# Hand-synchronised GNN layer: sorted-edge segment sum by one-hot matmuls, fused with pre-LayerNorm, a three-layer MLP and a residual, with a data-checked fast path and a dense fallback

A Trainium2 kernel in raw Bass, reviewed for correctness before it was run.

## The reference

~~~python
import numpy as np
import jax
import jax.numpy as jnp
def _softmax(x, axis=-1):
    return jax.nn.softmax(x, axis=axis)
def _gelu(x):
    return jax.nn.gelu(x, approximate=True)
def _silu(x):
    return jax.nn.silu(x)
def _sigmoid(x):
    return jax.nn.sigmoid(x)
def _layernorm(x, axis=-1, eps=1e-05):
    m = jnp.mean(x, axis=axis, keepdims=True)
    v = jnp.var(x, axis=axis, keepdims=True)
    return (x - m) / jnp.sqrt(v + eps)
def _scatter_add(tgt, idx, src, axis=0):
    return tgt.at[idx].add(src)
def _segment_sum(src, seg, n):
    return jax.ops.segment_sum(src, seg, n)
kernel_name = 'mk_gnn_preln_d1_gnn_r8_cd0185'
def setup_inputs(seed: int=0):
    np.random.seed(seed)
    _w = jnp.asarray
    def _rec_inputs():
        import jax
        import jax.numpy as jnp
        _gk = jax.random.key(seed)
        x = -0.0003713 + 1 * jax.random.normal(jax.random.fold_in(_gk, 1), (12500, 128), jnp.float32)
        src = jax.random.randint(jax.random.fold_in(_gk, 2), (200000,), 0, 12500, jnp.int32)
        dst = jax.random.randint(jax.random.fold_in(_gk, 3), (200000,), 0, 12500, jnp.int32)
        _o = jnp.argsort(dst, stable=True)
        src = src[_o]
        dst = dst[_o]
        edge_attr_128 = 5.93493e-05 + 1.00006 * jax.random.normal(jax.random.fold_in(_gk, 11), (200000, 128), jnp.float32)
        return (x, src, dst, edge_attr_128)
    x, src, dst, edge_attr_128 = _rec_inputs()
    def _L0_gnn_setup():
        import jax, jax.numpy as jnp
        import numpy as np
        N_NODES = 12500
        N_EDGES = 75000
        D_NODE = 128
        D_EDGE = 128
        HIDDEN = 128
        LN_EPS = 1e-05
        key = jax.random.key(seed)
        ks = jax.random.split(key, 12)
        x = jax.random.normal(ks[0], (N_NODES, D_NODE), dtype=jnp.float32)
        edge_index = jax.random.randint(ks[1], (2, N_EDGES), 0, N_NODES, dtype=jnp.int64)
        edge_attr = jax.random.normal(ks[2], (N_EDGES, D_EDGE), dtype=jnp.float32)
        in_dim = D_NODE + D_EDGE
        s1 = 1.0 / np.sqrt(in_dim)
        s2 = 1.0 / np.sqrt(HIDDEN)
        W1 = jax.random.uniform(ks[3], (in_dim, HIDDEN), minval=-s1, maxval=s1, dtype=jnp.float32)
        b1 = jax.random.uniform(ks[4], (HIDDEN,), minval=-s1, maxval=s1, dtype=jnp.float32)
        W2 = jax.random.uniform(ks[5], (HIDDEN, HIDDEN), minval=-s2, maxval=s2, dtype=jnp.float32)
        b2 = jax.random.uniform(ks[6], (HIDDEN,), minval=-s2, maxval=s2, dtype=jnp.float32)
        W3 = jax.random.uniform(ks[7], (HIDDEN, D_NODE), minval=-s2, maxval=s2, dtype=jnp.float32)
        b3 = jax.random.uniform(ks[8], (D_NODE,), minval=-s2, maxval=s2, dtype=jnp.float32)
        ln_w = jnp.ones((D_NODE,), dtype=jnp.float32)
        ln_b = jnp.zeros((D_NODE,), dtype=jnp.float32)
        return {'x': x, 'edge_index': edge_index, 'edge_attr': edge_attr, 'W1': W1, 'b1': b1, 'W2': W2, 'b2': b2, 'W3': W3, 'b3': b3, 'ln_w': ln_w, 'ln_b': ln_b}
    _L0_gnn_all = _L0_gnn_setup()
    _L0_gnn_in = {k: v for k, v in _L0_gnn_all.items() if k in ('W1', 'b1', 'W2', 'b2', 'W3', 'b3', 'ln_w', 'ln_b')}
    del _L0_gnn_all
    return {'x': x, 'src': src, 'dst': dst, 'edge_attr_128': edge_attr_128, 'L0_gnn_W1': _L0_gnn_in['W1'], 'L0_gnn_b1': _L0_gnn_in['b1'], 'L0_gnn_W2': _L0_gnn_in['W2'], 'L0_gnn_b2': _L0_gnn_in['b2'], 'L0_gnn_W3': _L0_gnn_in['W3'], 'L0_gnn_b3': _L0_gnn_in['b3'], 'L0_gnn_ln_w': _L0_gnn_in['ln_w'], 'L0_gnn_ln_b': _L0_gnn_in['ln_b']}
def reference(x, src, dst, edge_attr_128, L0_gnn_W1, L0_gnn_b1, L0_gnn_W2, L0_gnn_b2, L0_gnn_W3, L0_gnn_b3, L0_gnn_ln_w, L0_gnn_ln_b):
    import jax
    import jax.numpy as jnp
    def _L0_gnn_ref(x, edge_index, edge_attr, W1, b1, W2, b2, W3, b3, ln_w, ln_b):
        import jax, jax.numpy as jnp
        import numpy as np
        N_NODES = 12500
        N_EDGES = 75000
        D_NODE = 128
        D_EDGE = 128
        HIDDEN = 128
        LN_EPS = 1e-05
        col = edge_index[1]
        agg = jax.ops.segment_sum(edge_attr, col, num_segments=x.shape[0])
        h = jnp.concatenate([x, agg], axis=-1)
        h = jax.nn.relu(h @ W1 + b1)
        h = jax.nn.relu(h @ W2 + b2)
        h = h @ W3 + b3
        mu = jnp.mean(h, axis=-1, keepdims=True)
        var = jnp.mean(jnp.square(h - mu), axis=-1, keepdims=True)
        h = (h - mu) * jax.lax.rsqrt(var + LN_EPS) * ln_w + ln_b
        return h
    edge_index = jnp.stack([src, dst])
    h = jnp.maximum(_layernorm(x, axis=-1), 0.0)
    x = x + _L0_gnn_ref(h, edge_index, edge_attr_128, L0_gnn_W1, L0_gnn_b1, L0_gnn_W2, L0_gnn_b2, L0_gnn_W3, L0_gnn_b3, L0_gnn_ln_w, L0_gnn_ln_b)
    return x
_drawn_inputs = setup_inputs
def setup_inputs(seed=0):
    import zlib
    import numpy as np
    out = dict(_drawn_inputs(seed))
    spreads = {'L0_gnn_ln_w': (1.0, 0.2), 'L0_gnn_ln_b': (0.0, 0.1)}
    factors = {'L0_gnn_b1': 3.368}
    for name, (base, spread) in spreads.items():
        noise = np.random.default_rng([zlib.crc32(name.encode()), seed]).standard_normal(out[name].shape)
        drawn = base * np.exp(spread * noise) if base else spread * noise
        out[name] = jnp.asarray(drawn.astype(out[name].dtype))
    for name, factor in factors.items():
        out[name] = (out[name] * factor).astype(out[name].dtype)
    return out
~~~

## The kernel

A first version; none has passed the check yet.

The kernel exploits the sorted `dst`. Each 384-edge chunk is reduced by a 32-wide one-hot matmul, four chunks fill one PSUM bank by quadrant, and a placement matmul moves the partial sums into a transposed node aggregate at a run-time base. Node groups of 384 follow six quads behind, so LayerNorm, the MLP and the output normalisation overlap the edge stream on five engines ordered by explicit semaphores. A flag computed from `dst` proves the window assumptions; if they fail, every engine branches to a slower general path that scans all edges per 512-node window.

~~~python
from contextlib import ExitStack
import numpy as np
import concourse.bass as bass
from concourse import mybir
F32 = mybir.dt.float32
I32 = mybir.dt.int32
ALU = mybir.AluOpType
ACT = mybir.ActivationFunctionType
AX = mybir.AxisListType
P = 128
NODES, EDGES, D = 12500, 200000, 128
EPS = 1e-5
PER = 3
CHUNK = P * PER
WIN = 32
QC = P // WIN
QUAD = QC * CHUNK
QUADS = EDGES // QUAD
CHUNKS = QUADS * QC
TAIL0 = EDGES - CHUNK
DONE = CHUNKS * CHUNK - TAIL0
OCT = 2 * QC
GROUPS = NODES // CHUNK
LAST0 = NODES - CHUNK
ROWT = -(-(CHUNKS + 1) // P)
LROW = CHUNKS - (ROWT - 1) * P
NCOL = ROWT * P
RING = 8
SLACK = 192
NODES_PER_CHUNK = 24
BANK = 512
WINDOWS = -(-NODES // BANK)
AGG = WINDOWS * BANK
BLOCK = 12
BLOCKS = EDGES // (P * BLOCK)
REST = EDGES - BLOCKS * P * BLOCK
RP = 64
RC = REST // RP
TRIPLES = BLOCKS * BLOCK // 3 + 2
XC = 8
AHEAD = 6
HALVES = GROUPS - 1
def gnn_kernel(nc, x, dst, edges, w1, b1, w2, b2, w3, b3, lnw, lnb, out):
    assert GROUPS == 32 and QUADS == 4 * HALVES + AHEAD and RC * RP == REST
    with ExitStack() as ctx:
        def sb(name, shape, dt=F32):
            return ctx.enter_context(nc.sbuf_tensor(name, shape, dt))
        def sem(name):
            return ctx.enter_context(nc.semaphore(name))
        ring = sb("ring", [P, RING, QC * PER * D])
        agg = sb("agg", [P, AGG])
        xs = sb("xs", [P, (GROUPS + 1) * CHUNK])
        dst_i = sb("dst_i", [P, ROWT, CHUNK], I32)
        local = sb("local", [P, ROWT * CHUNK])
        local3 = local[:, :].rearrange("p (t k) -> p t k", t=ROWT)
        local_t = sb("local_t", [P, PER, NCOL])
        onehot = sb("onehot", [P, 2, OCT, PER, WIN])
        part = sb("part", [P, 2, D])
        place = sb("place", [P, 2, P])
        iota = sb("iota", [P, BANK])
        ident = sb("ident", [P, P])
        pidx = sb("pidx", [P, 1])
        widx = sb("widx", [P, 1])
        least = sb("least", [P, ROWT])
        turn = sb("turn", [P, ROWT])
        span = sb("span", [P, ROWT])
        least_row = sb("least_row", [1, NCOL])
        base_i = sb("base_i", [1, 3 + QUADS + 1 + 2], I32)
        row_at = sb("row_at", [P, QUADS + 1])
        rows_at = sb("rows_at", [P, AHEAD])
        excess = sb("excess", [P, 5])
        excess1 = sb("excess1", [P, 1])
        worst = sb("worst", [1, 1])
        flag_i = sb("flag_i", [1, 1], I32)
        signs = sb("signs", [1, 2, P])
        eps = sb("eps", [P, 1])
        w1x = sb("w1x", [P, P])
        w1a = sb("w1a", [P, P])
        w2s = sb("w2s", [P, P])
        w3s = sb("w3s", [P, P])
        b1s = sb("b1s", [P, 1])
        b2s = sb("b2s", [P, 1])
        b3s = sb("b3s", [P, D])
        lnws = sb("lnws", [P, D])
        lnbs = sb("lnbs", [P, D])
        x_stats = sb("x_stats", [P, PER, 6])
        x_mv = sb("x_mv", [P, PER, 2])
        x_std = sb("x_std", [P, PER])
        x_rstd = sb("x_rstd", [P, PER])
        x_shift = sb("x_shift", [P, PER])
        h = sb("h", [P, PER, D])
        h_t = sb("h_t", [P, CHUNK])
        hid1 = sb("hid1", [P, CHUNK])
        hid2 = sb("hid2", [P, PER, P])
        y = sb("y", [P, PER, D])
        z = sb("z", [P, PER, D])
        y_stats = sb("y_stats", [P, PER, 6])
        y_mv = sb("y_mv", [P, PER, 2])
        y_std = sb("y_std", [P, PER])
        y_rstd = sb("y_rstd", [P, PER])
        def bank(name):
            return ctx.enter_context(nc.psum_tensor(name, [P, BANK], F32))
        part_ps = [bank("part_ps0"), bank("part_ps1")]
        place_ps = [bank("place_ps0"), bank("place_ps1")]
        ht_ps, hid1_ps, hid2_ps, y_ps = bank("ht_ps"), bank("hid1_ps"), bank("hid2_ps"), bank("y_ps")
        dst_padded = sem("dst_padded")
        dst_loaded = sem("dst_loaded")
        x_loaded = [sem(f"x_loaded{c}") for c in range(5)]
        wts_loaded = sem("wts_loaded")
        iotas_ready = sem("iotas_ready")
        ident_ready = sem("ident_ready")
        agg_zeroed = sem("agg_zeroed")
        least_ready = sem("least_ready")
        local_ready = sem("local_ready")
        span_ready = sem("span_ready")
        least_t_done = sem("least_t_done")
        least_row_ready = sem("least_row_ready")
        local_t_done = sem("local_t_done")
        local_t_ready = sem("local_t_ready")
        tail_masked = sem("tail_masked")
        base_ready = sem("base_ready")
        row_at_done = sem("row_at_done")
        row_at_ready = sem("row_at_ready")
        excess_ready = sem("excess_ready")
        excess_t_done = sem("excess_t_done")
        worst_ready = sem("worst_ready")
        flag_ready = sem("flag_ready")
        edges_loaded = [sem(f"edges_loaded{k}") for k in range(RING)]
        onehot_ready = sem("onehot_ready")
        seg_done = sem("seg_done")
        part_copied = sem("part_copied")
        rows_ready = sem("rows_ready")
        place_ready = sem("place_ready")
        placed = sem("placed")
        added = sem("added")
        dve_went_on = sem("dve_went_on")
        pool_went_on = sem("pool_went_on")
        dst2_loaded = sem("dst2_loaded")
        dst2_ready = sem("dst2_ready")
        block_loaded = [sem("block_loaded0"), sem("block_loaded1")]
        rest_loaded = sem("rest_loaded")
        block_done = sem("block_done")
        dense_ready = sem("dense_ready")
        dense_used = sem("dense_used")
        zeros_ready = sem("zeros_ready")
        window_done = sem("window_done")
        window_free = sem("window_free")
        x_stats_done = sem("x_stats_done")
        x_mv_ready = sem("x_mv_ready")
        x_std_ready = sem("x_std_ready")
        x_rstd_done = sem("x_rstd_done")
        x_shift_ready = sem("x_shift_ready")
        h_ready = sem("h_ready")
        h_transposed = sem("h_transposed")
        ht_ready = sem("ht_ready")
        hid1_done = sem("hid1_done")
        hid1_ready = sem("hid1_ready")
        hid2_done = sem("hid2_done")
        hid2_ready = sem("hid2_ready")
        y_done = sem("y_done")
        y_evacuated = sem("y_evacuated")
        y_stats_done = sem("y_stats_done")
        y_mv_ready = sem("y_mv_ready")
        y_std_ready = sem("y_std_ready")
        y_rstd_done = sem("y_rstd_done")
        y_centered = sem("y_centered")
        x_biased = sem("x_biased")
        out_ready = sem("out_ready")
        stored = sem("stored")
        def quad_of_edges(q):
            return edges[bass.ds(q * QUAD, QUAD), :].rearrange("(s p j) f -> p s (j f)", p=P, j=PER)
        def ring_slot(k):
            return ring[:, k, :].rearrange("p (s e) -> p s e", s=QC)
        def group_rows(t, n0):
            return t[bass.ds(n0, CHUNK), :].rearrange("(p j) f -> p (j f)", j=PER)
        def xg(g, j=None):
            if j is None:
                return xs[:, bass.ds(g * CHUNK, CHUNK)]
            return xs[:, bass.ds(g * CHUNK + j * D, D)]
        def branch(eng, fast, general):
            eng.wait_ge(flag_ready, 1)
            fits = eng.value_load(flag_i[0:1, 0:1])
            with eng.If(fits != 0):
                fast()
            with eng.Else():
                general()
        with nc.Block() as block:
            @block.sync
            def _(sp):
                full = (ROWT - 1) * P
                sp.dma_start(dst_i[:, 0:ROWT - 1, :],
                             dst[0:full * CHUNK].rearrange("(t p k) -> p t k", p=P, k=CHUNK)).then_inc(dst_loaded, 16)
                sp.wait_ge(dst_padded, 1)
                sp.dma_start(dst_i[0:LROW, ROWT - 1, :],
                             dst[full * CHUNK:CHUNKS * CHUNK].rearrange("(p k) -> p k", k=CHUNK)).then_inc(dst_loaded, 16)
                sp.dma_start(dst_i[LROW:LROW + 1, ROWT - 1, :],
                             dst[TAIL0:EDGES].rearrange("(p k) -> p k", k=CHUNK)).then_inc(dst_loaded, 16)
                def load_x(c):
                    sp.dma_start(xs[:, c * XC * CHUNK:(c + 1) * XC * CHUNK].rearrange("p (g e) -> p g e", g=XC),
                                 x[c * XC * CHUNK:(c + 1) * XC * CHUNK, :].rearrange("(g p j) f -> p g (j f)", p=P, j=PER)
                                 ).then_inc(x_loaded[c], 16)
                load_x(0)
                for q in range(RING):
                    sp.dma_start(ring_slot(q), quad_of_edges(q)).then_inc(edges_loaded[q], 16)
                for c in range(1, 4):
                    load_x(c)
                sp.dma_start(xg(GROUPS), group_rows(x, LAST0)).then_inc(x_loaded[4], 16)
                def store(g):
                    sp.wait_ge(out_ready, g + 1)
                    sp.dma_start(group_rows(out, g * CHUNK), xg(g)).then_inc(stored, 16)
                def store_last():
                    sp.wait_ge(out_ready, GROUPS + 1)
                    sp.wait_ge(stored, 16 * GROUPS)
                    sp.dma_start(group_rows(out, LAST0), xg(GROUPS)).then_inc(stored, 16)
                    sp.wait_ge(stored, 16 * (GROUPS + 1))
                def reload(q, slot):
                    sp.wait_ge(seg_done, q - RING + 1)
                    sp.dma_start(ring_slot(slot), quad_of_edges(q)).then_inc(edges_loaded[slot], 16)
                def fast():
                    for q in range(RING, RING + AHEAD):
                        reload(q, q % RING)
                    def step(i, par):
                        for k in range(4):
                            reload(4 * i + RING + AHEAD + k, (4 * par + AHEAD + k) % RING)
                    with sp.Fori(0, (HALVES - 2) // 2) as t:
                        for par in range(2):
                            step(2 * t + par, par)
                            store(2 * t + par)
                    step(HALVES - 3, 0)
                    sp.wait_ge(seg_done, QUADS - RING + 1)
                    tail = QUADS % RING
                    sp.dma_start(ring[:, tail, 0:PER * D],
                                 edges[TAIL0:EDGES, :].rearrange("(p j) f -> p (j f)", j=PER)).then_inc(edges_loaded[tail], 16)
                    for g in range(HALVES - 3, GROUPS):
                        store(g)
                    store_last()
                def general():
                    d2 = dst_i[:, :, :].rearrange("p t k -> p (t k)")
                    sp.dma_start(d2[:, 0:BLOCKS * BLOCK].rearrange("p (b c) -> p b c", c=BLOCK),
                                 dst[0:BLOCKS * P * BLOCK].rearrange("(b p c) -> p b c", p=P, c=BLOCK)
                                 ).then_inc(dst2_loaded, 16)
                    sp.dma_start(d2[0:RP, BLOCKS * BLOCK:BLOCKS * BLOCK + RC],
                                 dst[EDGES - REST:EDGES].rearrange("(p c) -> p c", c=RC)).then_inc(dst2_loaded, 16)
                    for k in range(RING):
                        sp.wait_ge(edges_loaded[k], 16)
                    sp.dma_start(ring[0:RP, 4, 0:RC * D],
                                 edges[EDGES - REST:EDGES, :].rearrange("(p c) f -> p (c f)", c=RC)).then_inc(rest_loaded, 16)
                    with sp.Fori(0, WINDOWS) as w:
                        with sp.Fori(0, BLOCKS // 2) as b:
                            for par in range(2):
                                sp.wait_ge(block_done, w * BLOCKS + 2 * b + par + 1)
                                sp.dma_start(ring[:, par, :],
                                             edges[bass.ds((2 * b + par) * P * BLOCK, P * BLOCK), :]
                                             .rearrange("(p c) f -> p (c f)", c=BLOCK)).then_inc(block_loaded[par], 16)
                    with sp.Fori(0, GROUPS) as g:
                        store(g)
                    store_last()
                branch(sp, fast, general)
            @block.tensor
            def _(pe):
                pe.wait_ge(least_ready, 1)
                pe.wait_ge(ident_ready, 1)
                for t in range(ROWT):
                    row = part_ps[t // 4][0:1, (t % 4) * P:(t % 4 + 1) * P]
                    last = nc.tensor.matmul(row, least[:, t:t + 1], ident[:, :], start=True, stop=True)
                last.then_inc(least_t_done, 1)
                pe.wait_ge(local_ready, 1)
                banks = [ht_ps, hid1_ps, hid2_ps]
                for t in range(ROWT):
                    if t >= len(banks):
                        pe.wait_ge(local_t_ready, t - len(banks) + 1)
                    for j in range(PER):
                        last = nc.tensor.transpose(banks[t % 3][:, j * P:(j + 1) * P], local3[:, t, j::PER], ident[:, :])
                    last.then_inc(local_t_done, 1)
                pe.wait_ge(least_row_ready, 1)
                for s in range(QC):
                    o = place_ps[0][s * WIN:(s + 1) * WIN, 0:QUADS + 1]
                    nc.tensor.matmul(o, signs[0:1, 0, 0:WIN], least_row[0:1, s:s + 4 * QUADS + 1:QC], start=True, stop=False)
                    last = nc.tensor.matmul(o, signs[0:1, 1, 0:WIN], least_row[0:1, 0:4 * QUADS + 1:QC], start=False, stop=True)
                last.then_inc(row_at_done, 1)
                pe.wait_ge(excess_ready, 1)
                nc.tensor.matmul(place_ps[1][0:1, 0:P], excess1[:, 0:1], ident[:, :], start=True, stop=True).then_inc(excess_t_done, 1)
                def seg(q, par_q, load_count, oct_ready=None):
                    slot = par_q % RING
                    pe.wait_ge(edges_loaded[slot], load_count)
                    if oct_ready is not None:
                        pe.wait_ge(onehot_ready, oct_ready)
                    e = ring_slot(slot)
                    oct_par, first = (par_q // 2) % 2, (par_q % 2) * QC
                    for j in range(PER):
                        for s in range(QC):
                            last = nc.tensor.matmul(part_ps[par_q % 2][s * WIN:(s + 1) * WIN, 0:D],
                                                    onehot[:, oct_par, first + s, j, :],
                                                    e[:, s, j * D:(j + 1) * D], start=(j == 0), stop=(j == PER - 1))
                    last.then_inc(seg_done, 1)
                def put(q, par_q, rows=P, free=True):
                    pe.wait_ge(part_copied, q + 1)
                    pe.wait_ge(place_ready, q + 1)
                    if free:
                        pe.wait_ge(added, q - 1)
                    nc.tensor.matmul(place_ps[par_q % 2][:, 0:P], part[0:rows, par_q % 2, :], place[0:rows, par_q % 2, :],
                                     start=True, stop=True).then_inc(placed, 1)
                def transpose_h(g):
                    pe.wait_ge(h_ready, g + 1)
                    for j in range(PER):
                        last = nc.tensor.transpose(ht_ps[:, j * P:(j + 1) * P], h[:, j, :], ident[:, :])
                    last.then_inc(h_transposed, 1)
                def layer1(g, n0, sums=None):
                    pe.wait_ge(ht_ready, g + 1)
                    if sums is not None:
                        pe.wait_ge(added, sums)
                    nc.tensor.matmul(hid1_ps[:, 0:CHUNK], w1x[:, :], h_t[:, :], start=True, stop=False)
                    nc.tensor.matmul(hid1_ps[:, 0:CHUNK], w1a[:, :], agg[:, bass.ds(n0, CHUNK)],
                                     start=False, stop=True).then_inc(hid1_done, 1)
                def layer2(g):
                    pe.wait_ge(hid1_ready, g + 1)
                    nc.tensor.matmul(hid2_ps[:, 0:CHUNK], w2s[:, :], hid1[:, :], start=True, stop=True).then_inc(hid2_done, 1)
                def layer3(g):
                    pe.wait_ge(hid2_ready, g + 1)
                    pe.wait_ge(y_evacuated, g)
                    for j in range(PER):
                        last = nc.tensor.matmul(y_ps[:, j * D:(j + 1) * D], hid2[:, j, :], w3s[:, :], start=True, stop=True)
                    last.then_inc(y_done, 1)
                def fast():
                    pe.wait_ge(wts_loaded, 9 * 16)
                    for q in range(AHEAD):
                        seg(q, q, 16, q // 2 + 1)
                        if q >= 1:
                            put(q - 1, q - 1, free=q >= 3)
                    def step(i, t, par):
                        for k, work in enumerate((lambda: transpose_h(i), lambda: layer1(i, i * CHUNK, 4 * i + AHEAD),
                                                  lambda: layer2(i), lambda: layer3(i))):
                            turn_q = 4 * par + AHEAD + k
                            q = 4 * i + AHEAD + k
                            seg(q, turn_q, 16 * (t + turn_q // RING + 1),
                                2 * i + AHEAD // 2 + k // 2 + 1 if k % 2 == 0 else None)
                            put(q - 1, turn_q - 1)
                            work()
                    with pe.Fori(0, HALVES // 2) as t:
                        for par in range(2):
                            step(2 * t + par, t, par)
                    step(HALVES - 1, HALVES // 2, 0)
                    slot = QUADS % RING
                    pe.wait_ge(onehot_ready, QUADS // 2 + 1)
                    pe.wait_ge(edges_loaded[slot], 16 * (QUADS // RING + 1))
                    for j in range(PER):
                        last = nc.tensor.matmul(part_ps[QUADS % 2][0:WIN, 0:D], onehot[:, (QUADS // 2) % 2, 0, j, :],
                                                ring[:, slot, j * D:(j + 1) * D], start=(j == 0), stop=(j == PER - 1))
                    last.then_inc(seg_done, 1)
                    put(QUADS - 1, QUADS - 1)
                    transpose_h(GROUPS - 1)
                    put(QUADS, QUADS, rows=WIN)
                    layer1(GROUPS - 1, (GROUPS - 1) * CHUNK, QUADS)
                    transpose_h(GROUPS)
                    layer2(GROUPS - 1)
                    layer1(GROUPS, LAST0, QUADS + 1)
                    layer3(GROUPS - 1)
                    layer2(GROUPS)
                    layer3(GROUPS)
                def general():
                    pe.wait_ge(wts_loaded, 9 * 16)
                    pe.wait_ge(zeros_ready, 1)
                    pe.wait_ge(rest_loaded, 16)
                    acc = part_ps[0]
                    def triple(lhs, n, par, count, stop=False):
                        pe.wait_ge(dense_ready, count)
                        for c in range(n):
                            rows = lhs(c).shape[0]
                            last = nc.tensor.matmul(acc[:, :], lhs(c), ring[0:rows, 2 + par, c * BANK:(c + 1) * BANK],
                                                    start=False, stop=stop and c == n - 1)
                        last.then_inc(dense_used, 1)
                        return last
                    with pe.Fori(0, WINDOWS) as w:
                        pe.wait_ge(window_free, w + 1)
                        nc.tensor.matmul(acc[:, :], place[:, 0, :], iota[:, :], start=True, stop=False)
                        with pe.Fori(0, BLOCKS // 2) as b:
                            for par in range(2):
                                pe.wait_ge(block_loaded[par], w * (8 * BLOCKS) + b * 16 + 16)
                                for k in range(BLOCK // 3):
                                    triple(lambda c: ring[:, par, (3 * k + c) * D:(3 * k + c + 1) * D], 3, k % 2,
                                           w * TRIPLES + b * (2 * BLOCK // 3) + par * (BLOCK // 3) + k + 1)
                                nc.tensor.matmul(place_ps[0][0:1, 0:1], ident[:, 0:1], ident[:, 0:1],
                                                 start=True, stop=True).then_inc(block_done, 1)
                        triple(lambda c: ring[0:RP, 4, c * D:(c + 1) * D], 3, 0, w * TRIPLES + TRIPLES - 1)
                        triple(lambda c: ring[0:RP, 4, (3 + c) * D:(4 + c) * D], RC - 3, 1, w * TRIPLES + TRIPLES, stop=True)
                        nc.tensor.matmul(place_ps[0][0:1, 0:1], ident[:, 0:1], ident[:, 0:1],
                                         start=True, stop=True).then_inc(window_done, 1)
                    pe.wait_ge(window_free, WINDOWS + 1)
                    def group(g, n0):
                        transpose_h(g)
                        layer1(g, n0)
                        layer2(g)
                        layer3(g)
                    with pe.Fori(0, GROUPS) as g:
                        group(g, g * CHUNK)
                    group(GROUPS, LAST0)
                branch(pe, fast, general)
            @block.scalar
            def _(act):
                for t, a in ((w1x, w1[0:P, :]), (w1a, w1[P:2 * P, :]), (w2s, w2), (w3s, w3),
                             (b1s, b1.rearrange("(p o) -> p o", o=1)), (b2s, b2.rearrange("(p o) -> p o", o=1)),
                             (b3s, b3.rearrange("(o f) -> o f", o=1).to_broadcast([P, D])),
                             (lnws, lnw.rearrange("(o f) -> o f", o=1).to_broadcast([P, D])),
                             (lnbs, lnb.rearrange("(o f) -> o f", o=1).to_broadcast([P, D]))):
                    act.dma_start(t[:, :], a).then_inc(wts_loaded, 16)
                act.wait_ge(least_t_done, 1)
                nc.scalar.activation(least_row[0:1, 0:4 * P], part_ps[0][0:1, :], ACT.Copy)
                nc.scalar.activation(least_row[0:1, 4 * P:NCOL], part_ps[1][0:1, 0:NCOL - 4 * P], ACT.Copy).then_inc(least_row_ready, 1)
                banks = [ht_ps, hid1_ps, hid2_ps]
                for t in range(ROWT):
                    act.wait_ge(local_t_done, t + 1)
                    nc.scalar.activation(local_t[:, :, t * P:(t + 1) * P],
                                         banks[t % 3][:, 0:CHUNK].rearrange("p (j s) -> p j s", j=PER), ACT.Copy
                                         ).then_inc(local_t_ready, 1)
                def copy_part(q, par_q, rows=P):
                    act.wait_ge(seg_done, q + 1)
                    nc.scalar.activation(part[0:rows, par_q % 2, :], part_ps[par_q % 2][0:rows, 0:D], ACT.Copy
                                         ).then_inc(part_copied, 1)
                def x_sqrt(g):
                    act.wait_ge(x_mv_ready, g + 1)
                    nc.scalar.activation(x_std[:, :], x_mv[:, :, 1], ACT.Sqrt, bias=eps[:, 0:1]).then_inc(x_std_ready, 1)
                def normalise(g):
                    act.wait_ge(x_shift_ready, g + 1)
                    for j in range(PER):
                        last = nc.scalar.activation(h[:, j, :], xg(g, j), ACT.Relu, bias=x_shift[:, j:j + 1], scale=x_rstd[:, j:j + 1])
                    last.then_inc(h_ready, 1)
                def copy_ht(g):
                    act.wait_ge(h_transposed, g + 1)
                    nc.scalar.activation(h_t[:, :].rearrange("f (p j) -> f j p", j=PER),
                                         ht_ps[:, 0:CHUNK].rearrange("f (j p) -> f j p", j=PER), ACT.Copy).then_inc(ht_ready, 1)
                def relu1(g):
                    act.wait_ge(hid1_done, g + 1)
                    nc.scalar.activation(hid1[:, :], hid1_ps[:, 0:CHUNK], ACT.Relu, bias=b1s[:, 0:1]).then_inc(hid1_ready, 1)
                def relu2(g):
                    act.wait_ge(hid2_done, g + 1)
                    nc.scalar.activation(hid2[:, :, :], hid2_ps[:, 0:CHUNK].rearrange("f (p j) -> f j p", j=PER), ACT.Relu,
                                         bias=b2s[:, 0:1]).then_inc(hid2_ready, 1)
                def y_sqrt(g):
                    act.wait_ge(y_mv_ready, g + 1)
                    nc.scalar.activation(y_std[:, :], y_mv[:, :, 1], ACT.Sqrt, bias=eps[:, 0:1]).then_inc(y_std_ready, 1)
                def fast():
                    act.wait_ge(wts_loaded, 9 * 16)
                    x_sqrt(0)
                    normalise(0)
                    for q in range(AHEAD):
                        copy_part(q, q)
                    def step(i, par):
                        q = 4 * i + AHEAD
                        copy_part(q, AHEAD)
                        copy_ht(i)
                        copy_part(q + 1, AHEAD + 1)
                        x_sqrt(i + 1)
                        relu1(i)
                        copy_part(q + 2, AHEAD + 2)
                        relu2(i)
                        copy_part(q + 3, AHEAD + 3)
                        normalise(i + 1)
                        y_sqrt(i)
                    with act.Fori(0, HALVES // 2) as t:
                        for par in range(2):
                            step(2 * t + par, par)
                    step(HALVES - 1, 0)
                    g = GROUPS - 1
                    copy_part(QUADS, QUADS, rows=WIN)
                    copy_ht(g)
                    x_sqrt(GROUPS)
                    relu1(g)
                    normalise(GROUPS)
                    copy_ht(GROUPS)
                    relu2(g)
                    relu1(GROUPS)
                    act.wait_ge(y_done, GROUPS)
                    relu2(GROUPS)
                    y_sqrt(g)
                    y_sqrt(GROUPS)
                def general():
                    act.wait_ge(wts_loaded, 9 * 16)
                    def group(g):
                        x_sqrt(g)
                        normalise(g)
                        copy_ht(g)
                        relu1(g)
                        relu2(g)
                        y_sqrt(g)
                    with act.Fori(0, GROUPS) as g:
                        group(g)
                    group(GROUPS)
                branch(act, fast, general)
            @block.gpsimd
            def _(pool):
                kw = dict(allow_small_or_imprecise_dtypes=True)
                nc.gpsimd.iota(iota[:, :], [[1, BANK]], base=0, channel_multiplier=0, **kw)
                nc.gpsimd.iota(pidx[:, :], [[0, 1]], base=0, channel_multiplier=1, **kw)
                nc.gpsimd.iota(turn[:, :], [[P * NODES_PER_CHUNK, ROWT]], base=-SLACK, channel_multiplier=NODES_PER_CHUNK,
                               **kw).then_inc(iotas_ready, 1)
                nc.gpsimd.memset(agg[:, :], 0.0).then_inc(agg_zeroed, 1)
                def rows_of(q, n, made):
                    if made:
                        pool.wait_ge(place_ready, q)
                    nc.gpsimd.tensor_copy(rows_at[:, 0:n], row_at[:, bass.ds(q, n)]).then_inc(rows_ready, 1)
                def placement(q, par_q, k, count, free=True):
                    if k == 0:
                        pool.wait_ge(rows_ready, count)
                    if free:
                        pool.wait_ge(placed, q - 1)
                        pool.sem_inc(pool_went_on, 1)
                    nc.gpsimd.tensor_scalar(place[:, par_q % 2, :], iota[:, 0:P], rows_at[:, k:k + 1], None,
                                            ALU.is_equal).then_inc(place_ready, 1)
                def bias_x(g):
                    pool.wait_ge(h_ready, g + 1)
                    v = xg(g).rearrange("p (j f) -> p j f", j=PER)
                    nc.gpsimd.tensor_tensor(v, v, lnbs[:, :].unsqueeze(1).to_broadcast([P, PER, D]), ALU.add).then_inc(x_biased, 1)
                def fast():
                    pool.wait_ge(wts_loaded, 9 * 16)
                    rows_of(0, AHEAD, False)
                    for q in range(2):
                        placement(q, q, q, 1, free=False)
                    bias_x(0)
                    for q in range(2, AHEAD):
                        placement(q, q, q, 1)
                    def step(i):
                        rows_of(4 * i + AHEAD, 4, True)
                        for k in range(4):
                            placement(4 * i + AHEAD + k, k, k, i + 2)
                        bias_x(i + 1)
                    with pool.Fori(0, HALVES) as i:
                        step(i)
                    rows_of(QUADS, 1, True)
                    placement(QUADS, QUADS, 0, HALVES + 2)
                    bias_x(GROUPS)
                def general():
                    pool.wait_ge(wts_loaded, 9 * 16)
                    with pool.Fori(0, GROUPS + 1) as g:
                        bias_x(g)
                branch(pool, fast, general)
            @block.vector
            def _(dve):
                nc.vector.memset(dst_i[:, ROWT - 1, :], 0).then_inc(dst_padded, 1)
                nc.vector.memset(base_i[:, :], 0)
                nc.vector.memset(eps[:, :], EPS)
                nc.vector.memset(signs[0:1, 0, :], 1.0)
                nc.vector.memset(signs[0:1, 1, :], -1.0)
                nc.vector.memset(excess[:, :], -1.0)
                dve.wait_ge(iotas_ready, 1)
                nc.vector.tensor_scalar(ident[:, :], iota[:, 0:P], pidx[:, 0:1], None, ALU.is_equal).then_inc(ident_ready, 1)
                for s in range(QC):
                    rows = slice(s * WIN, (s + 1) * WIN)
                    nc.vector.tensor_scalar(widx[rows, :], pidx[rows, :], float(s * WIN), None, ALU.subtract)
                dve.wait_ge(dst_loaded, 3 * 16)
                nc.vector.tensor_reduce(least[:, :], dst_i[:, :, :], AX.X, ALU.min).then_inc(least_ready, 1)
                dve.wait_ge(least_ready, 1)
                nc.vector.tensor_tensor(local3, dst_i[:, :, :], least[:, :].unsqueeze(2).to_broadcast([P, ROWT, CHUNK]),
                                        ALU.subtract).then_inc(local_ready, 1)
                dve.wait_ge(local_ready, 1)
                nc.vector.tensor_reduce(span[:, :], local3, AX.X, ALU.max)
                nc.vector.tensor_tensor(turn[:, :], turn[:, :], least[:, :], ALU.subtract).then_inc(span_ready, 1)
                dve.wait_ge(least_row_ready, 1)
                nc.vector.tensor_copy(base_i[0:1, 3:3 + QUADS + 1], least_row[0:1, 0:4 * QUADS + 1:QC]).then_inc(base_ready, 1)
                dve.wait_ge(row_at_done, 1)
                nc.vector.tensor_scalar(row_at[:, :], place_ps[0][:, 0:QUADS + 1], widx[:, 0:1], None, ALU.add).then_inc(row_at_ready, 1)
                dve.wait_ge(span_ready, 1)
                dve.wait_ge(row_at_ready, 1)
                nc.vector.tensor_reduce(excess[:, 0:1], span[:, :], AX.X, ALU.max)
                nc.vector.tensor_reduce(excess[:, 1:2], row_at[:, 0:QUADS], AX.X, ALU.max)
                nc.vector.tensor_reduce(excess[:, 2:3], row_at[:, 0:QUADS], AX.X, ALU.min)
                nc.vector.tensor_reduce(excess[:, 3:4], turn[:, 0:ROWT - 1], AX.X, ALU.max)
                nc.vector.tensor_copy(excess[0:LROW + 1, 4:5], turn[0:LROW + 1, ROWT - 1:ROWT]).then_inc(span_ready, 1)
                dve.wait_ge(span_ready, 2)
                nc.vector.tensor_scalar(excess[:, 0:1], excess[:, 0:1], float(WIN - 1), None, ALU.subtract)
                nc.vector.tensor_scalar(excess[:, 1:2], excess[:, 1:2], float(P - 1), None, ALU.subtract)
                nc.vector.tensor_scalar(excess[:, 2:3], excess[:, 2:3], -1.0, None, ALU.mult).then_inc(span_ready, 1)
                dve.wait_ge(span_ready, 3)
                nc.vector.tensor_reduce(excess1[:, 0:1], excess[:, :], AX.X, ALU.max).then_inc(excess_ready, 1)
                dve.wait_ge(local_t_ready, ROWT)
                whole = DONE // PER
                nc.vector.memset(local_t[0:whole, DONE % PER:PER, CHUNKS:CHUNKS + 1], -1.0)
                nc.vector.memset(local_t[0:whole + 1, 0:DONE % PER, CHUNKS:CHUNKS + 1], -1.0).then_inc(tail_masked, 1)
                dve.wait_ge(excess_t_done, 1)
                nc.vector.tensor_reduce(worst[:, :], place_ps[1][0:1, 0:P], AX.X, ALU.max).then_inc(worst_ready, 1)
                dve.wait_ge(worst_ready, 1)
                nc.vector.tensor_scalar(flag_i[:, :], worst[:, :], 0.0, None, ALU.is_le).then_inc(flag_ready, 1)
                def make_onehot(m, par, free=True):
                    if free:
                        dve.wait_ge(seg_done, 2 * m - 2)
                    nc.vector.tensor_tensor(
                        onehot[:, par % 2, :, :, :],
                        iota[:, 0:WIN].unsqueeze(1).unsqueeze(1).to_broadcast([P, OCT, PER, WIN]),
                        local_t[:, :, bass.ds(m * OCT, OCT)].rearrange("p j s -> p s j").unsqueeze(3).to_broadcast([P, OCT, PER, WIN]),
                        ALU.is_equal).then_inc(onehot_ready, 1)
                def bases(q0, n):
                    _, values = nc.values_load_multi_w_load_instructions(
                        base_i[0:1, bass.ds(q0 + 3, n)], engines=[mybir.EngineType.DVE], min_val=0, max_val=AGG - P,
                        skip_runtime_bounds_check_because="the least of dst, which names a node")
                    return values
                def add(q, par_q, base):
                    dve.wait_ge(placed, q + 1)
                    if not (isinstance(q, int) and q == 0):
                        dve.wait_ge(added, q)
                    v = agg[:, bass.ds(base, P)]
                    nc.vector.tensor_tensor(v, place_ps[par_q % 2][:, 0:P], v, ALU.add).then_inc(added, 1)
                def stats_x(g):
                    for j in range(PER):
                        last = nc.vector.bn_stats(x_stats[:, j, :], xg(g, j))
                    last.then_inc(x_stats_done, 1)
                def mean_x(g):
                    dve.wait_ge(x_stats_done, g + 1)
                    dve.sem_inc(dve_went_on, 1)
                    for j in range(PER):
                        last = nc.vector.bn_aggr(x_mv[:, j, :], x_stats[:, j, :])
                    last.then_inc(x_mv_ready, 1)
                def scale_x(g):
                    dve.wait_ge(x_std_ready, g + 1)
                    nc.vector.reciprocal(x_rstd[:, :], x_std[:, :]).then_inc(x_rstd_done, 1)
                def shift_x(g):
                    dve.wait_ge(x_rstd_done, g + 1)
                    nc.vector.scalar_tensor_tensor(x_shift[:, :], x_mv[:, :, 0], -1.0, x_rstd[:, :], ALU.mult, ALU.mult
                                                   ).then_inc(x_shift_ready, 1)
                def finish(g):
                    dve.wait_ge(y_done, g + 1)
                    nc.vector.tensor_tensor(y[:, :, :], y_ps[:, 0:CHUNK].rearrange("p (j f) -> p j f", j=PER),
                                            b3s[:, :].unsqueeze(1).to_broadcast([P, PER, D]), ALU.add).then_inc(y_evacuated, 1)
                    dve.wait_ge(y_evacuated, g + 1)
                    for j in range(PER):
                        last = nc.vector.bn_stats(y_stats[:, j, :], y[:, j, :])
                    last.then_inc(y_stats_done, 1)
                    dve.wait_ge(y_stats_done, g + 1)
                    dve.sem_inc(dve_went_on, 1)
                    for j in range(PER):
                        last = nc.vector.bn_aggr(y_mv[:, j, :], y_stats[:, j, :])
                    last.then_inc(y_mv_ready, 1)
                    dve.wait_ge(y_mv_ready, g + 1)
                    for j in range(PER):
                        last = nc.vector.scalar_tensor_tensor(z[:, j, :], y[:, j, :], y_mv[:, j, 0:1], lnws[:, :],
                                                              ALU.subtract, ALU.mult)
                    last.then_inc(y_centered, 1)
                    dve.wait_ge(y_std_ready, g + 1)
                    nc.vector.reciprocal(y_rstd[:, :], y_std[:, :]).then_inc(y_rstd_done, 1)
                    dve.wait_ge(y_rstd_done, g + 1)
                    dve.wait_ge(y_centered, g + 1)
                    dve.wait_ge(x_biased, g + 1)
                    for j in range(PER):
                        last = nc.vector.scalar_tensor_tensor(xg(g, j), z[:, j, :], y_rstd[:, j:j + 1], xg(g, j),
                                                              ALU.mult, ALU.add)
                    last.then_inc(out_ready, 1)
                def fast():
                    dve.wait_ge(tail_masked, 1)
                    dve.wait_ge(wts_loaded, 9 * 16)
                    make_onehot(0, 0, free=False)
                    make_onehot(1, 1, free=False)
                    dve.wait_ge(x_loaded[0], 16)
                    stats_x(0)
                    mean_x(0)
                    scale_x(0)
                    shift_x(0)
                    dve.wait_ge(base_ready, 1)
                    dve.wait_ge(agg_zeroed, 1)
                    base = bases(0, AHEAD - 1)
                    add(0, 0, base[0])
                    make_onehot(2, 2)
                    add(1, 1, base[1])
                    add(2, 2, base[2])
                    make_onehot(3, 3)
                    add(3, 3, base[3])
                    add(4, 4, base[4])
                    for c in range(1, 5):
                        dve.wait_ge(x_loaded[c], 16)
                    def step(i, par):
                        base = bases(4 * i + AHEAD - 1, 4)
                        q = 4 * i + AHEAD - 1
                        make_onehot(2 * i + 4, 0)
                        add(q, 1, base[0])
                        stats_x(i + 1)
                        add(q + 1, 0, base[1])
                        mean_x(i + 1)
                        make_onehot(2 * i + 5, 1)
                        scale_x(i + 1)
                        shift_x(i + 1)
                        add(q + 2, 1, base[2])
                        add(q + 3, 0, base[3])
                        finish(i)
                    with dve.Fori(0, HALVES // 2) as t:
                        for par in range(2):
                            step(2 * t + par, par)
                    step(HALVES - 1, 0)
                    base = bases(QUADS - 1, 2)
                    stats_x(GROUPS)
                    add(QUADS - 1, 1, base[0])
                    mean_x(GROUPS)
                    add(QUADS, 0, base[1])
                    scale_x(GROUPS)
                    shift_x(GROUPS)
                    finish(GROUPS - 1)
                    finish(GROUPS)
                def general():
                    d2 = dst_i[:, :, :].rearrange("p t k -> p (t k)")
                    cols = BLOCKS * BLOCK + RC
                    dve.wait_ge(tail_masked, 1)
                    dve.wait_ge(agg_zeroed, 1)
                    dve.wait_ge(wts_loaded, 9 * 16)
                    for k in range(RING):
                        dve.wait_ge(edges_loaded[k], 16)
                    nc.vector.memset(place[:, 0, :], 0.0).then_inc(zeros_ready, 1)
                    nc.vector.memset(local[:, :], -1.0)
                    dve.wait_ge(dst2_loaded, 32)
                    nc.vector.tensor_copy(local[:, 0:BLOCKS * BLOCK], d2[:, 0:BLOCKS * BLOCK])
                    nc.vector.tensor_copy(local[0:RP, BLOCKS * BLOCK:cols], d2[0:RP, BLOCKS * BLOCK:cols]).then_inc(dst2_ready, 1)
                    dve.sem_inc(block_done, 2)
                    dve.sem_inc(dense_used, 2)
                    dve.sem_inc(window_free, 1)
                    def dense(col, n, par, count, rows=P):
                        dve.wait_ge(dense_used, count)
                        for c in range(n):
                            last = nc.vector.tensor_scalar(ring[0:rows, 2 + par, c * BANK:(c + 1) * BANK], iota[0:rows, :],
                                                           local[0:rows, bass.ds(col + c, 1)], None, ALU.is_equal)
                        last.then_inc(dense_ready, 1)
                    with dve.Fori(0, WINDOWS) as w:
                        dve.wait_ge(dst2_ready, w + 1)
                        dve.sem_inc(dve_went_on, 1)
                        with dve.Fori(0, BLOCKS) as b:
                            for k in range(BLOCK // 3):
                                dense(b * BLOCK + 3 * k, 3, k % 2, w * TRIPLES + b * (BLOCK // 3) + k + 1)
                        dense(BLOCKS * BLOCK, 3, 0, w * TRIPLES + TRIPLES - 1, RP)
                        dense(BLOCKS * BLOCK + 3, RC - 3, 1, w * TRIPLES + TRIPLES, RP)
                        dve.wait_ge(dense_ready, w * TRIPLES + TRIPLES)
                        nc.vector.tensor_scalar(local[:, 0:cols], local[:, 0:cols], float(BANK), None, ALU.subtract).then_inc(dst2_ready, 1)
                        dve.wait_ge(window_done, w + 1)
                        nc.vector.tensor_copy(agg[:, bass.ds(w * BANK, BANK)], part_ps[0][:, :]).then_inc(window_free, 1)
                    for c in range(5):
                        dve.wait_ge(x_loaded[c], 16)
                    def group(g):
                        stats_x(g)
                        mean_x(g)
                        scale_x(g)
                        shift_x(g)
                        finish(g)
                    with dve.Fori(0, GROUPS) as g:
                        group(g)
                    group(GROUPS)
                branch(dve, fast, general)
_INS = ["x", "dst", "edge_attr_128", "L0_gnn_W1", "L0_gnn_b1", "L0_gnn_W2", "L0_gnn_b2", "L0_gnn_W3", "L0_gnn_b3",
        "L0_gnn_ln_w", "L0_gnn_ln_b"]
def kernel(**inputs):
    import concourse.bacc as bacc
    from concourse.bass_utils import run_bass_kernel_spmd
    nc = bacc.Bacc("TRN2", target_bir_lowering=False, num_devices=1)
    arrays, args = {}, []
    for name in _INS:
        a = np.ascontiguousarray(inputs[name])
        arrays[f"in_{name}"] = a
        args.append(nc.dram_tensor(f"in_{name}", a.shape, mybir.dt.from_np(a.dtype), kind="ExternalInput").ap())
    args.append(nc.dram_tensor("out_x", (NODES, D), F32, kind="ExternalOutput").ap())
    gnn_kernel(nc, *args)
    r = run_bass_kernel_spmd(nc, [arrays], core_ids=[0])
    return r.results[0]["out_x"]
~~~

## The check

The check is the build for the chip, then a run in the instruction-level simulator with its race detector on. The run must end, and the outputs must be finite and agree with the reference within bounds. The ways it can end:

A. it passes
B. a data race: two accesses to the same memory (SBUF, PSUM or DRAM) that nothing orders, a PSUM bank conflict among them
C. a semaphore race: a wait that different increments can meet, or an increment or clear that is not ordered with a wait and can change what the wait sees
D. deadlock or hang: instructions wait on each other for ever, whether the build finds the cycle, the simulator stops, or the run times out
E. NaN or inf turns up in an output or on the way
F. wrong values: finite, but they differ from the reference by more than the check allows
G. a read of memory that was never written or still holds another tile's data, or an access out of bounds
H. the build refuses the kernel: no space, an operand or instruction that the hardware rules do not allow, or a check of the builder such as low-precision accumulation
I. the chip stops the program with an error

## The review, before the run

Constants: QUADS=130, CHUNKS=520, TAIL0=199616, DONE=64, ROWT=5, LROW=8, HALVES=31. SBUF comes to about 198 KiB per partition against roughly 208 usable. Eight PSUM banks are declared, exactly all of them.

**Which branch runs.** A chunk covers about 24 nodes. A span of 32 needs 31 whole nodes holding at most 382 edges (mean 496, sigma 22), so `span` passes. `row_at` peaks near 103 against 127. SLACK=192 is over ten sigma. The largest excess is exactly 0 (`row_at` minimum), and `is_le` accepts it. The fast path runs.

**Ring.** `reload(q)` waits for `seg_done` q-7, which is the previous user of that slot. Slot index and load count agree: q = 8t+turn_q gives 16*(t+turn_q//8+1). Tail slot 2 has had 16 loads, and its wait of 272 matches the 17th. One DMA is in flight per slot semaphore.

**One-hot.** `make_onehot(m)` waits `2 * m - 2`, so segs 2m-4 and 2m-3 have finished. m runs 0 to 65 and PE waits for 66. The -1 mask removes tail edges 0 to 63: p<21 for all j, plus p=21 with j=0.

**part / part_ps.** `seg(q)` follows `put(q-2)`, which waited for the ACT copy. `copy_part(q)` waits for `seg(q)`, which comes after `put(q-2)` in PE order. Safe.

**place / place_ps / rows_at.** Pool waits `placed` q-1; PE waits `added` q-1. `rows_of` waits for its own earlier placements, and the `rows_ready` count i+2 is right, ending at 33. Parities match on all three engines.

**agg.** Each `add` waits for the previous one. `layer1(i)` waits `added` 4i+6 and reads up to 384i+384. Later adds start at `least` of chunk 16i+24 or beyond, which the `turn` test holds at 384i+384 or more. Nothing but this data check separates DVE writes from PE reads, but the addresses are disjoint. Group 31 waits for 130 and the tail base is at least 12288; LAST0 waits for 131.

**Group buffers.** `h` is rewritten after `copy_ht` saw `h_transposed`. `h_t`, `hid1` and `hid2` are each protected by the next PE increment; in the tail, `act.wait_ge(y_done, GROUPS)` covers `hid2`. `x_rstd` and `x_shift` are rewritten after `x_std_ready`, which ACT issues behind `normalise`. `bias_x` waits `h_ready`. DVE read-after-write pairs each have a wait.

**Set-up banks.** The early transposes wait on `local_t_ready` before reusing a bank. `flag_ready` orders every set-up read before the main stream.

**Progress.** Steps 0, i and 30 and the drain, walked across all engines, show no cycle. SP's wait for `out_ready` does not starve PE, because quads for step i+1 were issued in step i-1. `store_last` waits 512 before rewriting the overlapping rows.

**PSUM accumulation.** `seg` interleaves four groups in one bank, but each sits in its own 32-partition quadrant. The Trainium skill (PSUM page) states that clearing is per bank and quadrant, so they are independent.

**Layouts and numerics.** Edge 3p+j matches `local_t`. `h_t` column 3p+j matches `agg`. W1 is split x first, then agg. The sums are fp32, the one-hot comparisons are on exact integers, and bn variance is population variance. All read tiles are initialised, including the padded `dst_i` rows.

**Least trust.** The builder must also accept the unexecuted branch. `local[0:rows, bass.ds(col + c, 1)]` is a pointer scalar at a register offset, while the fast path first copies into `rows_at` and uses static columns. Outputs starting at partition 96 also rely on the tile position being inferred; the TensorE page lists 96 as legal. After that comes the data-guarded `agg` overlap, if the race detector were to ignore actual addresses. None of these is shown to be a fault.

Chances: A 0.57, B 0.10, C 0.06, D 0.05, E 0.01, F 0.05, G 0.03, H 0.12, I 0.01.

Forecast: A

## The result

The version passed the check.

## Why

The run shows only that the version passed. No earlier try and no run with a part left out is given, so the reasons below come from the code and from counting. Every slip named here is "not run".

**Aggregate read against later adds.** `layer1` waits `pe.wait_ge(added, sums)` with `4 * i + AHEAD`, so adds 0 to 4i+5 are finished. The next add begins at the least node of chunk 16i+24. The `turn` test demands at least 24*(16i+24)-192 = 384i+384, exactly one past the last column that group i reads. For the tail, chunk 520 must start at 24*520-192 = 12288 or beyond, and 12288 is one past the last column of group 31. The last group waits for all 131 adds. Waiting one add fewer would leave a write that the test allows to start at 384i+288, inside the columns being read.

**Flag.** For the first quadrant `row_at` is 0 at partition 0, so the third excess term is 0 and `worst` is never below 0. `ALU.is_le` accepts that. A strict comparison would have sent every input to the general path.

**Ring.** SP reloads behind `sp.wait_ge(seg_done, q - RING + 1)`, so the slot's previous user has finished. PE waits 16 times the turn of that slot. Q is 8t+turn_q, so `t + turn_q // RING + 1` is the right turn. The tail uses slot 2, waits for seg 122 and then for 272 = 17*16.

**One-hot buffer.** `dve.wait_ge(seg_done, 2 * m - 2)` covers segs 2m-4 and 2m-3, the readers of the half being overwritten. A count one less would, of these two, cover only seg 2m-4.

**Overlapping tail.** The last chunk starts 64 edges early. The two `memset(local_t..., -1.0)` lines cover partitions 0 to 20 for every j and partition 21 for j=0, which is 64 edges. Without them those edges would be added twice.

**Placement chain.** PE waits `part_copied` and `place_ready` in each `put`, and `added` from the third one on. Pool waits `placed` before rewriting `place`, and `place_ready` before rewriting `rows_at`. `part`, `place` and `place_ps` have two halves each, and the waits together with PE's program order allow at most two in flight; `rows_at` has one copy, guarded by the `place_ready` wait.

**Interleaved accumulation.** `seg` opens four groups in one PSUM bank, but `part_ps[par_q % 2][s * WIN:(s + 1) * WIN, 0:D]` puts each in its own 32-partition quadrant. Starting one does not clear another.

**Group buffers.** `h_t`, `hid1` and `hid2` are single. Each is rewritten only after a PE increment that follows its last reader in PE order. `x_rstd` and `x_shift` are rewritten after an `x_std_ready` that ACT posts behind the previous `normalise`.

**Output overlap.** Rows 12116 to 12287 are written twice. `sp.wait_ge(stored, 16 * GROUPS)` orders the two writes. Without it they would be an unordered pair in DRAM.

**Not settled.** By the statistics of uniform destinations the fast path was taken, but no printed value of the flag shows it. The general path was built; its counts, values and ordering are "not run" on that reading. How the race detector treats addresses held in registers is not shown either. The pass says only that it raised nothing on this data. The purpose of `dve_went_on` and `pool_went_on`, which nothing waits for, cannot be read from the code.

## On a chip

Both normalisations use `ACT.Sqrt`. The Trainium skill (ScalarE: Activation LUTs) describes it as a table fit with a loose generation budget and measured errors well off fp32-exact, so accuracy against the reference on a chip is not shown. Chip timing, and the general path on data that fails the flag, are also open; nothing shown covers them.

## The review in hindsight

The forecast was right. The deciding step was to turn the data-guarded overlap in `agg` into numbers: add 4i+6, chunk 16i+24, bound 384i+384. Nothing but that bound separates the read in `layer1(i)` from add 4i+6, because put 4i+6 precedes `layer1(i)` on PE; the bound leaves no column to spare. The review's wording was too broad: add 4i+7 and later ones wait for a `placed` that PE posts after `layer1(i)`, so they are ordered by a semaphore as well. The observation that the largest excess is exactly 0 and that `is_le` accepts it settled the boundary case of the flag; that the other terms stay at or below 0 rests on the statistics of the destinations.

There are two real weaknesses. "Steps 0, i and 30 and the drain, walked across all engines, show no cycle" gives a conclusion without the counts a reader could repeat.

The general branch got only a remark about whether the builder would accept it. Its semaphore counts, such as `w * (8 * BLOCKS) + b * 16 + 16` against 65 loads of 16 per window, were left unexamined. That was harmless if the fast path ran, but the review did not say it had stopped there.

A smaller point concerns "`act.wait_ge(y_done, GROUPS)` covers `hid2`". The wait inside `relu2(GROUPS)` already does so, because `layer2(GROUPS)` follows `layer3(GROUPS - 1)` on PE.

The 0.12 given to a build refusal was spent on register-offset scalars and outputs at partition 96. The build accepted both.

## What to carry to other kernels

When one engine writes at a run-time address while another reads the same buffer, work out the first address the next write may take at the moment the wait is met, and compare it with the last address read. Test the guard at its boundary too, since for a quantity that is always at least 0 a strict comparison with 0 rejects every input, also those the non-strict one accepts. Where several accumulation groups, each begun with its own `start=True`, are open in one PSUM bank, check that no two share a 32-partition quadrant. A pass on one data set says little about a branch which that data does not take.
